# A change to a kernel

A Trainium2 kernel in raw Bass for eight cores. Each change is traced through the code before it is run; then its result is given, and at the end why.

## The inputs

From the reference program:

~~~python
kernel_name = 'mk_seq_postln_d1_jaxref_1024_0c76b8'
def setup_inputs(seed: int = 0):
    np.random.seed(seed)
    _w = jnp.asarray
    def _L0_attn_setup():
        import jax, jax.numpy as jnp
        import numpy as np
        B, S, D = (4, 2048, 1024)
        DK, DV = (1024, 1024)
        key = jax.random.key(seed)
        ks = jax.random.split(key, 5)
        x = jax.random.normal(ks[0], (B, S, D), dtype=jnp.float32)
        scale = 1.0 / np.sqrt(D)
        Wq = jax.random.normal(ks[1], (D, DK), dtype=jnp.float32) * scale
        Wk = jax.random.normal(ks[2], (D, DK), dtype=jnp.float32) * scale
        Wv = jax.random.normal(ks[3], (D, DV), dtype=jnp.float32) * scale
        Wo = jax.random.normal(ks[4], (DV, DV), dtype=jnp.float32) * (1.0 / np.sqrt(DV))
        return {'x': x, 'Wq': Wq, 'Wk': Wk, 'Wv': Wv, 'Wo': Wo}
    _L0_attn_in = _L0_attn_setup()
    def _L0_ffn_setup():
        import jax, jax.numpy as jnp
        import numpy as np
        EMBED_DIM = 1024
        HIDDEN_DIM = 4096
        NUM_EXPERTS = 8
        TOP_K = 2
        key = jax.random.key(seed)
        ks = jax.random.split(key, 4)
        std1 = float(np.sqrt(2.0 / EMBED_DIM))
        std2 = float(np.sqrt(2.0 / HIDDEN_DIM))
        x = jax.random.normal(ks[0], (1, 2048, EMBED_DIM), dtype=jnp.float32)
        w_router = jax.random.normal(ks[1], (EMBED_DIM, NUM_EXPERTS), dtype=jnp.float32) * 0.02
        w1 = jax.random.normal(ks[2], (NUM_EXPERTS, EMBED_DIM, HIDDEN_DIM), dtype=jnp.float32) * std1
        b1 = jnp.zeros((NUM_EXPERTS, HIDDEN_DIM), dtype=jnp.float32)
        w2 = jax.random.normal(ks[3], (NUM_EXPERTS, HIDDEN_DIM, EMBED_DIM), dtype=jnp.float32) * std2
        b2 = jnp.zeros((NUM_EXPERTS, EMBED_DIM), dtype=jnp.float32)
        return {'x': x, 'w_router': w_router, 'w1': w1, 'b1': b1, 'w2': w2, 'b2': b2}
    _L0_ffn_in = _L0_ffn_setup()
    _d = {
        "L0_attn_x": _L0_attn_in["x"],
        "L0_attn_Wq": _L0_attn_in["Wq"],
        "L0_attn_Wk": _L0_attn_in["Wk"],
        "L0_attn_Wv": _L0_attn_in["Wv"],
        "L0_attn_Wo": _L0_attn_in["Wo"],
        "L0_ffn_w_router": _L0_ffn_in["w_router"],
        "L0_ffn_w1": _L0_ffn_in["w1"],
        "L0_ffn_b1": _L0_ffn_in["b1"],
        "L0_ffn_w2": _L0_ffn_in["w2"],
        "L0_ffn_b2": _L0_ffn_in["b2"],
    }
    _x0 = _d["L0_attn_x"]
    _d["L0_attn_x"] = jax.random.normal(jax.random.fold_in(jax.random.key(seed), 1), (8, 4096, 1024), dtype=_x0.dtype)
    del _x0
    return _d
~~~

## The kernel

This version passes the check below. Parts that the changes do not touch are left out, as marked.

~~~python
import numpy as np
import ml_dtypes
import concourse.bass as bass
import concourse.mybir as mybir
from concourse.bass_utils import run_bass_kernel_spmd
F32 = mybir.dt.float32
BF16 = mybir.dt.bfloat16
U32 = mybir.dt.uint32
AF = mybir.ActivationFunctionType
ALU = mybir.AluOpType
AX = mybir.AxisListType
S = 4096
DM = 1024
DH = 4096
NE = 8
DC = DM // 128
HC = DH // 128
NT = S // 128
NG = NT // 2
NEG = -1.0e30
EPS = 1e-5
STAGES = [(12, 4), (8, 2), (7, 1)]
NS = sum(n for n, _ in STAGES)
NBIG = STAGES[0][0]
W2KEEP = 6
NW2D = HC - 4 * W2KEEP
CONV_FLIGHT = 3
def blocks_of(qt):
    return qt // 4 + 1
def blocks_before(qt):
    return sum(blocks_of(t) for t in range(qt))
def strips_of(g):
    return g // 2 + 1
def strips_before(g):
    return sum(strips_of(i) for i in range(g))
def build_nc():
    nc = bass.Bass("TRN2", target_bir_lowering=False)
    T, V, A, G, SP = nc.tensor, nc.vector, nc.scalar, nc.gpsimd, nc.sync
    def dram_in(name, shape):
        return nc.dram_tensor(name, shape, F32, kind="ExternalInput").ap()
    def dram(name, shape, dt):
        return nc.dram_tensor(name, shape, dt, kind="Internal").ap()
# ... lines 43 to 47 left out
    wr_h = dram_in("wr", [DM, NE])
    w1_h = dram_in("w1", [NE, DM, DH])
    b1_h = dram_in("b1", [NE, DH])
    w2_h = dram_in("w2", [NE, DH, DM])
    b2_h = dram_in("b2", [NE, DM])
    y_h = nc.dram_tensor("y", [S, DM], F32, kind="ExternalOutput").ap()
# ... lines 54 to 56 left out
    x1_h = dram("x1_dram", [S, DM], BF16)
    list_h = dram("places", [NE * S, 2], U32)
    og_h = dram("og", [2 * S, DM], BF16)
    f32 = np.float32
    ar = np.arange
    eye_c = nc.inline_tensor(np.eye(128, dtype=ml_dtypes.bfloat16), "eyec")
    eye8_c = nc.inline_tensor(np.eye(8, dtype=f32), "eye8c")
    tri_c = nc.inline_tensor(np.where(ar(128)[None, :] <= ar(128)[:, None], 0.0, NEG)
                             .astype(ml_dtypes.bfloat16), "tric")
    before_c = nc.inline_tensor(np.triu(np.ones((128, 128)), 1).astype(ml_dtypes.bfloat16), "beforec")
    ones_c = nc.inline_tensor(np.ones((128, 128), dtype=ml_dtypes.bfloat16), "onesc")
    sacc_c = nc.inline_tensor(np.tile(32.0 * ar(8), (128, 1)).astype(ml_dtypes.bfloat16), "saccc")
    none_c = nc.inline_tensor(np.full((128, 512), 1 << 24, dtype=np.uint32), "nonec")
    token = (128 * ar(NT)[None, :] + ar(128)[:, None])[:, :, None]
    tok_c = nc.inline_tensor(np.stack([np.broadcast_to(token, (128, NT, 2)),
                                       2 * token + ar(2)[None, None, :]], -1)
                             .reshape(128, NT * 4).astype(np.uint32), "tokc")
    rows = lambda v: np.tile(np.asarray(v, f32).reshape(1, -1), (128, 1))
    parts = [
# ... lines 76 to 83 left out
        ("e99", rows(ar(8) - 99.0)),
        ("p4", (128.0 * ar(4)[None, :] + ar(128)[:, None]).astype(f32)),
        ("p", ar(128)[:, None].astype(f32)),
        ("eps", np.full((128, 1), EPS, f32)),
        ("pw2", (128.0 * ar(4 * W2KEEP, HC)[None, :] + ar(128)[:, None]).astype(f32)),
        ("pw1", (ar(4)[:, None] + 512.0 * ar(8)[None, :]).reshape(1, 32) + 4.0 * ar(128)[:, None]),
    ]
    at, col = {}, 0
    for n, a in parts:
        at[n] = slice(col, col + a.shape[1])
        col += a.shape[1]
    cst_c = nc.inline_tensor(np.concatenate([a.astype(f32) for _, a in parts], 1), "cstc")
    def sem(name):
        return nc.alloc_semaphore(name)
    def sbt(name, shape, dt):
        return nc.alloc_sbuf_tensor(name, shape, dt)
# ... lines 100 to 102 left out
    before = sbt("before", [128, 128], BF16)
    ones = sbt("ones", [128, 128], BF16)
    cst = sbt("cst", [128, col], F32)
# ... lines 106 to 128 left out
    def attention_memory():
        with nc.sbuf_tensor("x_tm", [128, NT, DM], BF16) as x_tm, \
                nc.sbuf_tensor("xT", [128, 8, DC, 512], BF16) as xT, \
                nc.sbuf_tensor("wvo", [128, DC, DM], BF16) as wvo:
            def prep():
                with nc.sbuf_tensor("wa", [128, DC, DM], BF16) as wa, \
                        nc.sbuf_tensor("wkq", [128, 2 * DC, DM], BF16) as wkq:
                    return wa, wkq
            def loop():
                with nc.sbuf_tensor("row", [128, 3, S], BF16) as row, \
                        nc.sbuf_tensor("pT", [128, 2, 4, 256], BF16) as pT, \
                        nc.sbuf_tensor("uT", [128, DC, 256], BF16) as uT, \
                        nc.sbuf_tensor("xr32", [128, 2, DM], F32) as xr32, \
                        nc.sbuf_tensor("x1t", [128, 2, DM], BF16) as x1t, \
                        nc.sbuf_tensor("x1T", [128, 2, DC, 128], BF16) as x1T, \
                        nc.sbuf_tensor("gq_sb", [128, 2, DC, 256], BF16) as gq:
                    return row, pT, uT, xr32, x1t, x1T, gq
# ... lines 146 to 149 left out
    wk_raw, wqT = wkq[:, 0:DC, :], wkq[:, DC:2 * DC, :]
    def flat(ap):
        return ap.rearrange("p a b c -> p (a b c)")
    wv_raw = flat(xT[:, 2:4]).rearrange("p (a b) -> p a b", b=DM)
    wo_raw = flat(xT[:, 4:6]).rearrange("p (a b) -> p a b", b=DM)
# ... lines 155 to 160 left out
    def expert_memory():
        with nc.sbuf_tensor("hT", [128, HC, 512], BF16) as hT, \
                nc.sbuf_tensor("w1_sb", [128, 4, DC, 1024], BF16) as w1, \
                nc.sbuf_tensor("w2_sb", [128, 8, 4, DM], BF16) as w2, \
                nc.sbuf_tensor("idx", [128, NS, 4], U32) as idx, \
                nc.sbuf_tensor("lst", [128, NS, 4, 2], U32) as lst, \
                nc.sbuf_tensor("widx", [128, NS], U32) as widx, \
                nc.sbuf_tensor("w1idx", [128, NBIG, 4, DC], U32) as w1idx, \
                nc.sbuf_tensor("w2idx", [128, NS, NW2D], U32) as w2idx, \
                nc.sbuf_tensor("ohj", [128, NS, NE], F32) as ohj, \
                nc.sbuf_tensor("b1x", [128, HC, NE], F32) as b1x, \
                nc.sbuf_tensor("b1j", [128, 2, HC], F32) as b1j, \
                nc.sbuf_tensor("xr_sb", [128, 4, DM], BF16) as xr, \
                nc.sbuf_tensor("xgT", [128, DC, 512], BF16) as xgT, \
                nc.sbuf_tensor("orow", [128, 4, DM], BF16) as orow, \
                nc.sbuf_tensor("wT", [24, S], BF16) as wT:
            return hT, w1, w2, idx, lst, widx, w1idx, w2idx, ohj, b1x, b1j, xr, xgT, orow, wT
    (hT, w1, w2, idx, lst, widx, w1idx, w2idx, ohj, b1x, b1j, xr, xgT, orow, wT) = expert_memory()
    scratch = hT[:].rearrange("p a b -> p (a b)").bitcast(F32)
    scol = 0
    def cut(*shape):
        nonlocal scol
        n = int(np.prod(shape))
        ap = scratch[:, scol:scol + n]
        scol += n
        if len(shape) == 2:
            ap = ap.rearrange("p (a b) -> p a b", b=shape[1])
        return ap
    mt_n = cut(8)
    mt_T = cut(8, 32)
    mt_left = cut(8)
    mt_done = cut(8)
    mt_full = cut(8)
    mt_rest = cut(8)
    mt_m = cut(8, 16)
    mt_from = cut(8)
    mt_cnt = cut(8)
    mt_v = cut(32)
    mt_hi = cut(32)
    mt_lo = cut(32)
    mt_u = cut(32)
    mt_t = cut(32)
    mt_ge = cut(12, 32)
    mt_M = cut(12, 32)
    mt_base = cut(NS)
    mt_end = cut(NS)
    mt_e = cut(NS + 1)
    mt_oe = cut(12, 8)
    mt_idx = cut(NS, 4)
    mt_pen = cut(NS, 4)
    mt_same = cut(NS)
    mt_w = cut(NS)
    mt_w1 = cut(NBIG, 32)
    mt_w2 = cut(NS, NW2D)
    mt_w24 = cut(NT * 12).bitcast(BF16).rearrange("p (t e) -> p t e", e=24)
    NCB = 8
    c_x1 = w1[:].rearrange("p a b c -> p (a b c)").rearrange("p (a b) -> p a b", b=DM)
    cbuf = w2[:].rearrange("p a b c -> p (a b c)")
    c_ab = cbuf[:, 0:2 * NCB * DM].rearrange("p (a k b) -> p a k b", k=2, b=DM)
    c_y = cbuf[:, 2 * NCB * DM:2 * NCB * DM + 6 * DM].bitcast(F32).rearrange("p (a b) -> p a b", b=DM)
    c_d = cbuf[:, 2 * NCB * DM + 6 * DM:2 * NCB * DM + 6 * DM + 512].rearrange("p (a b) -> p a b", b=128)
    bS = nc.alloc_psum_tensor("bS", [128, 2, 512], F32)
    bT = nc.alloc_psum_tensor("bT", [128, 512], F32)
    bR = nc.alloc_psum_tensor("bR", [128, 512], F32)
    bU = nc.alloc_psum_tensor("bU", [128, 4, 512], F32)
# ... lines 226 to 230 left out
    def hidden_bank(k, c):
        b = c % 5 if c < HC - 3 else c - (HC - 3)
        return bH[b] if b < 3 else bU[:, 2 * (tiles_before[k] % 2) + b - 3, :]
    def hidden_before(k, c):
        if c < 3:
            return HC * (k - 1) + HC - 3 + c + 1 if k else 0
        if c < 5:
            return HC * (k - 1) + HC - 3 if k else 0
        return HC * k + (c - 5 if c < HC - 3 else c - 4) + 1
    def c_sum(t):
        return bS[:] if t % 3 == 2 else bU[:, 2 * (t % 3):2 * (t % 3) + 2, :]
    s_const = sem("consts_in")
    s_wr = sem("wr_in")
# ... lines 244 to 286 left out
    s_meta = sem("dve_big_slots_table")
    s_meta2 = sem("dve_slot_table")
    s_w24 = sem("dve_w24")
    s_wT = sem("pe_wT")
# ... lines 291 to 315 left out
    TR = ([("wq", c) for c in range(8)] + [("wk", c) for c in range(8)] +
          [("wv", c) for c in range(8)] + [("x", t) for t in range(NT)])
    MM = ([("a", c, h) for c in range(8) for h in range(2)] +
# ... lines 319 to 322 left out
    def copied(count, even):
        return (count + 1) // 2 if even else count // 2
    def tr_source(k):
        kind, c = k
        if kind == "x":
            return lambda d: x_tm[:, c, d * 128:(d + 1) * 128]
        src = {"wq": wa, "wk": wk_raw, "wv": wv_raw}[kind]
        return lambda d: src[:, c, d * 128:(d + 1) * 128]
    def tr_target(k):
        kind, c = k
        if kind == "x":
            return xT[:, c // 4, :, (c % 4) * 128:(c % 4 + 1) * 128]
        dst = {"wq": wqT, "wk": wkT, "wv": wvT}[kind]
        return dst[:, :, c * 128:(c + 1) * 128]
    def mm_target(k):
        kind, c, h = k
        if kind == "g":
            return gst[:, c % 4, h, :]
        return {"a": wa, "vo": wvo}[kind][:, c, h * 512:(h + 1) * 512]
    tiles = [m for n, m in STAGES for _ in range(n)]
    tiles_before = [sum(tiles[:i]) for i in range(NS + 1)]
    def pe_program():
        def transposes(k):
            i = tr_at[k]
            if i >= 4:
                T.wait_ge(s_trA if i % 2 == 0 else s_trV, copied(i - 3, i % 2 == 0))
            src = tr_source(k)
            for d in range(8):
                ins = T.transpose(bU16[:, i % 4, d * 128:(d + 1) * 128], src(d), eye[:])
            ins.then_inc(s_tr, 1)
        def product(k, left, right):
            i = mm_at[k]
            if i >= 2:
                T.wait_ge(s_mmA if i % 2 == 0 else s_mmV, copied(i - 1, i % 2 == 0))
            for d in range(DC):
                ins = T.matmul(bS[:, i % 2, :], left(d), right(d), start=(d == 0),
                               stop=(d == DC - 1))
            ins.then_inc(s_mm, 1)
        def all_copied(count):
            T.wait_ge(s_trA, copied(count, True))
            T.wait_ge(s_trV, copied(count, False))
        def all_products_out(count):
            T.wait_ge(s_mmA, copied(count, True))
            T.wait_ge(s_mmV, copied(count, False))
        T.wait_ge(s_const, 16 * 9)
        for c in range(HC):
            ins = T.transpose(bT[:, c * 8:(c + 1) * 8], b1raw[0:8, c * 128:(c + 1) * 128], eye8[:])
        ins.then_inc(s_b1, 1)
# ... lines 371 to 401 left out
        def scores(qt, first=0, last=8):
            if qt % 2 == 0 and first == 0:
                T.wait_ge(s_gq[(qt // 2) % 2], 16 * (qt // 4 + 1))
            for b in range(first, min(last, blocks_of(qt))):
# ... lines 406 to 447 left out
        def x1_transposes(qt):
            T.wait_ge(s_x1, qt + 1)
            if qt % 2 == 0:
                T.wait_ge(s_pos, qt // 2)
            else:
                T.wait_ge(s_R1a, qt)
            for d in range(DC):
                ins = T.transpose(bR16[:, d * 128:(d + 1) * 128],
                                  x1t[:, qt % 2, d * 128:(d + 1) * 128], eye[:])
            ins.then_inc(s_R1, 1)
        def logits(g):
            T.wait_ge(s_R1a, 2 * g + 2)
            for t in range(2):
                for d in range(DC):
                    ins = T.matmul(bR[:, t * 8:(t + 1) * 8], x1T[:, t, d, :], wr_sb[:, d, :],
                                   start=(d == 0), stop=(d == DC - 1))
            ins.then_inc(s_R2, 1)
        def ranks(g):
            T.wait_ge(s_sel, g + 1)
            for t in range(2):
                o = bR[:, 16 + t * 8:24 + t * 8]
                T.matmul(o, before[:], sel[:, t, :], start=True, stop=False)
                if t:
                    T.matmul(o, ones[:], sel[:, 0, :], start=False, stop=False)
                ins = T.matmul(o, ones[:], sacc[:], start=False, stop=True)
            ins.then_inc(s_R3, 1)
        def attention_out(g):
            T.wait_ge(s_Ua, g + 1)
            T.wait_ge(s_Uv, g + 1)
            for t in range(2):
                for h in range(2):
                    for d in range(DC):
                        ins = T.matmul(bU[:, 2 * t + h, :], uT[:, d, t * 128:(t + 1) * 128],
                                       wvo[:, d, h * 512:(h + 1) * 512], start=(d == 0),
                                       stop=(d == DC - 1))
                ins.then_inc(s_O, 1)
# ... lines 484 to 519 left out
        ins.then_inc(s_wT, 1)
        def rows_transposes(k, i):
            m = tiles_before[k] + i
            if i == 0:
                T.wait_ge(s_xr, 16 * tiles_before[k + 1])
            if m >= 1:
                T.wait_ge(s_Xv, m)
            for d in range(DC):
                ins = T.transpose(bX16[:, d * 128:(d + 1) * 128],
                                  xr[:, i, d * 128:(d + 1) * 128], eye[:])
            ins.then_inc(s_X, 1)
        def hidden(k):
            n = 128 * tiles[k]
            T.wait_ge(s_Xv, tiles_before[k + 1])
            for c in range(HC):
                i = HC * k + c
                if c % 8 == 0:
                    T.wait_ge(s_w1[c // 8], w1_count(k))
                if hidden_before(k, c):
                    T.wait_ge(s_gelu, hidden_before(k, c))
                if c == 3 and tiles_before[k] >= 2:
                    T.wait_ge(s_Fv, tiles_before[k] - 1)
                for d in range(DC):
                    ins = T.matmul(hidden_bank(k, c)[:, 0:n],
                                   w1[:, c // 8, d, (c % 8) * 128:(c % 8 + 1) * 128],
                                   xgT[:, d, 0:n], start=(d == 0), stop=(d == DC - 1))
                ins.then_inc(s_h, 1)
        def expert_out(k, i):
            m = tiles_before[k] + i
            if m >= 2:
                T.wait_ge(s_Fv, m - 1)
            for c in range(HC):
                if i == 0:
                    T.wait_ge(s_gelu, HC * k + max(c, HC - 4) + 1)
                    if c % 4 == 0:
                        T.wait_ge(s_w2[c // 4], 16 * (k + 1) * (1 if c // 4 < W2KEEP else 4))
                for h in range(2):
                    ins = T.matmul(bU[:, 2 * (m % 2) + h, :], hT[:, c, i * 128:(i + 1) * 128],
                                   w2[:, c // 4, c % 4, h * 512:(h + 1) * 512],
                                   start=(c == 0), stop=(c == HC - 1))
                if i == tiles[k] - 1 and c % 4 == 3 and c < HC - 1:
                    ins.then_inc(s_w2f, 1)
            ins.then_inc(s_F, 1)
        T.wait_ge(s_meta, 1)
        T.wait_ge(s_wTa, 1)
        for i in range(tiles[0]):
            rows_transposes(0, i)
        for k in range(NS):
            hidden(k)
            for i in range(tiles[k]):
                if k + 1 < NS and i < tiles[k + 1]:
                    rows_transposes(k + 1, i)
                expert_out(k, i)
        T.wait_ge(s_Fv, tiles_before[NS])
        for t in range(NT):
            if t % 8 == 0:
                T.wait_ge(s_cx[t // 8], 16)
            T.wait_ge(s_ca[t % NCB], 16 * (t // NCB + 1))
            T.wait_ge(s_cd, t + 1)
            if t >= 3:
                T.wait_ge(s_cy, t - 2)
            for h in range(2):
                o = c_sum(t)[:, h, :]
                hs = slice(h * 512, (h + 1) * 512)
                T.matmul(o, eye[:], c_x1[:, t, hs], start=True, stop=False)
                T.matmul(o, c_d[:, 2 * (t % 2), :], c_ab[:, t % NCB, 0, hs], start=False, stop=False)
# ... lines 586 to 588 left out
    def w1_count(k):
        return 16 * (DC * min(k + 1, NBIG) + max(0, k + 1 - NBIG))
    def dve_program():
        vv = 0
        def own(ins):
            nonlocal vv
            ins.then_inc(s_own, 1)
            vv += 1
            V.wait_ge(s_own, vv)
        V.wait_ge(s_const, 16 * 9)
        V.wait_ge(s_b1, 1)
        V.tensor_copy(out=b1T[:].rearrange("p a b -> p (a b)"), in_=bT[:, 0:HC * NE]).then_inc(s_b1v, 1)
        own(V.tensor_copy(out=b2cut[:, 0, :], in_=b2raw))
        own(V.tensor_sub(b2raw, b2raw, b2cut[:, 0, :]))
        own(V.tensor_copy(out=b2cut[:, 1, :], in_=b2raw))
        own(V.tensor_sub(b2raw, b2raw, b2cut[:, 1, :]))
        V.tensor_copy(out=b2cut[:, 2, :], in_=b2raw).then_inc(s_b2v, 1)
        def copy_transposes(k):
            i = tr_at[k]
            if i % 2 == 1:
                V.wait_ge(s_tr, i + 1)
                V.tensor_copy(out=tr_target(k),
                              in_=bU16[:, i % 4, :].rearrange("p (a b) -> p a b", b=128)
                              ).then_inc(s_trV, 1)
        def product_out(k):
            i = mm_at[k]
            if i % 2 == 1:
# ... lines 616 to 618 left out
                if k[0] != "g":
                    V.tensor_copy(out=mm_target(k), in_=bS[:, i % 2, :]).then_inc(s_mmV, 1)
                else:
                    if k[1] >= 4 and k[2] == 1:
                        V.wait_ge(s_gst[k[1] % 4], 32 * (k[1] // 4))
                    V.tensor_scalar_mul(mm_target(k), bS[:, i % 2, :], 1.0 / 32.0
# ... lines 625 to 654 left out
        def sum_out(g):
            V.wait_ge(s_PV, strips_before(g + 1))
            V.tensor_copy(out=uT[:, 4:8, :].rearrange("p a b -> p (a b)"),
                          in_=bU[:, 2:4, :].rearrange("p a b -> p (a b)")).then_inc(s_Uv, 1)
# ... lines 659 to 674 left out
        def positions(g):
            V.wait_ge(s_R3, g + 1)
            rk = bR[:, 16:32].rearrange("p (a b) -> p a b", b=8)
            V.tensor_tensor(out=tmp[:, :, 0, :], in0=oh[:, :, 0, :], in1=rk, op=ALU.mult)
            own(V.tensor_tensor(out=tmp[:, :, 1, :], in0=oh[:, :, 1, :], in1=rk, op=ALU.mult))
            own(V.tensor_reduce(out=posf[:], in_=tmp[:], axis=AX.X, op=ALU.add))
            own(V.tensor_copy(out=pos[:, 2 * g:2 * g + 2, :], in_=posf[:]))
            own(V.tensor_add(sacc[:], sacc[:], sel[:, 0, :]))
            V.tensor_add(sacc[:], sacc[:], sel[:, 1, :]).then_inc(s_pos, 1)
        def weights(g):
            V.wait_ge(s_p8, g + 1)
            own(V.tensor_reduce(out=sm[:, 0:2], in_=p8[:], axis=AX.X, op=ALU.add))
            own(V.reciprocal(sm[:, 2:4], sm[:, 0:2]))
            w = wts[:, 2 * g:2 * g + 2, :]
            own(V.tensor_tensor(out=w, in0=p8[:, :, 0:2],
                                in1=sm[:, 2:4].unsqueeze(2).to_broadcast([128, 2, 2]), op=ALU.mult))
            own(V.tensor_tensor(out=tmp[:].rearrange("p a b c -> p (a b) c"),
                                in0=oh[:].rearrange("p a b c -> p (a b) c"),
                                in1=w.rearrange("p a b -> p (a b)").unsqueeze(2)
                                .to_broadcast([128, 4, 8]), op=ALU.mult))
            own(V.tensor_add(w8[:, 2 * g:2 * g + 2, :], tmp[:, :, 0, :], tmp[:, :, 1, :]))
        def layer_norm(g):
            for t in range(2):
# ... lines 698 to 701 left out
                V.scalar_tensor_tensor(
                    out=xr32[:, t, :], in0=bU[:, 2 * t:2 * t + 2, :].rearrange("p a b -> p (a b)"),
                    scalar=sm[:, 0:1], in1=xr32[:, t, :], op0=ALU.mult,
                    op1=ALU.add).then_inc(s_Ov, 1)
                V.wait_ge(s_Ov, qt + 1)
                V.bn_stats(bst[:, t, 0:6], xr32[:, t, 0:512])
                own(V.bn_stats(bst[:, t, 6:12], xr32[:, t, 512:1024]))
                V.bn_aggr(mv[:, t, :], bst[:, t, :]).then_inc(s_var, 1)
            for t in range(2):
# ... lines 711 to 715 left out
                V.tensor_scalar(out=x1t[:, qt % 2, :], in0=xr32[:, t, :],
                                scalar1=mv[:, t, 0:1], scalar2=rstd[:, t, 1:2],
                                op0=ALU.subtract, op1=ALU.mult).then_inc(s_x1, 1)
        scores_out(0)
        scores_out(1)
        for i in range(4):
            V.wait_ge(s_gst[i], 32 * 2)
        for g in range(NG + 1):
# ... lines 724 to 737 left out
            if g < NG:
                layer_norm(g)
        def bc(ap, n):
            return ap.unsqueeze(1).to_broadcast([128, n, ap.shape[-1]])
        V.tensor_scalar(out=lst[:].rearrange("p a b c -> p (a b c)"),
                        in0=cst[:, 0:1].to_broadcast([128, NS * 8]), scalar1=0.0, scalar2=1.0e6,
                        op0=ALU.mult, op1=ALU.add)
        V.memset(xr[:, 3, :], 0.0)
        V.memset(mt_e[:, 0:1], -1.0)
        V.memset(mt_done, 0.0)
        V.wait_ge(s_cnt, 1)
        V.tensor_copy(out=mt_cnt, in_=bR[:, 0:8])
        own(V.tensor_tensor(out=mt_n, in0=bR[:, 0:8], in1=cst[:, at["base"]][:, 0:8],
                            op=ALU.subtract))
        own(V.tensor_tensor(out=mt_T, in0=mt_n.unsqueeze(2).to_broadcast([128, 8, 32]),
                            in1=bc(cst[:, at["thr"]], 8), op=ALU.is_ge))
        own(V.tensor_reduce(out=mt_left, in_=mt_T, axis=AX.X, op=ALU.add))
        def by_class(ap):
            return ap.rearrange("p (a b) -> p a b", b=8)
        j0 = 0
        for stage, (n, m) in enumerate(STAGES):
            ne = 8 * m
            js = slice(j0, j0 + n)
            v, hi, lo, u = mt_v[:, 0:ne], mt_hi[:, 0:ne], mt_lo[:, 0:ne], mt_u[:, 0:ne]
            ge, M = mt_ge[:, 0:n, 0:ne], mt_M[:, 0:n, 0:ne]
            if m > 1:
                mult = cst[:, at["m4" if m == 4 else "m2"]]
                mm = mt_m[:, :, 0:32 // m]
                own(V.tensor_tensor(out=mm, in0=mt_left.unsqueeze(2).to_broadcast([128, 8, 32 // m]),
                                    in1=bc(mult, 8), op=ALU.is_ge))
                own(V.tensor_reduce(out=mt_full, in_=mm, axis=AX.X, op=ALU.add))
                V.tensor_copy(out=v[:, 0:8], in_=mt_full)
                own(V.scalar_tensor_tensor(out=mt_rest, in0=mt_full, scalar=-float(m), in1=mt_left,
                                           op0=ALU.mult, op1=ALU.add))
                sizes = cst[:, at["size"]][:, 8 * (5 - m):32]
                own(V.tensor_tensor(out=by_class(v[:, 8:ne]), in0=bc(mt_rest, m - 1),
                                    in1=by_class(sizes), op=ALU.is_equal))
            else:
                own(V.tensor_copy(out=v, in_=mt_left))
            own(V.tensor_tensor_scan(out=hi, data0=cst[:, at["one"]][:, 0:ne], data1=v, initial=0.0,
                                     op0=ALU.mult, op1=ALU.add))
            V.scalar_tensor_tensor(out=mt_from, in0=mt_done, scalar=128.0,
                                   in1=cst[:, at["base"]][:, 0:8], op0=ALU.mult, op1=ALU.add)
            own(V.tensor_sub(lo, hi, v))
            V.tensor_copy(out=u[:, 0:8], in_=mt_from)
            if m > 1:
                V.scalar_tensor_tensor(out=by_class(u[:, 8:ne]), in0=bc(mt_full, m - 1),
                                       scalar=128.0 * m, in1=bc(mt_from, m - 1), op0=ALU.mult,
                                       op1=ALU.add)
            jj = cst[:, at["j"]][:, 0:n].unsqueeze(2).to_broadcast([128, n, ne])
            V.tensor_tensor(out=ge, in0=jj, in1=bc(lo, n), op=ALU.is_ge)
            own(V.tensor_tensor(out=M, in0=jj, in1=bc(hi, n), op=ALU.is_lt))
            V.scalar_tensor_tensor(out=u, in0=lo, scalar=-128.0 * m, in1=u, op0=ALU.mult,
                                   op1=ALU.add)
            own(V.tensor_tensor(out=M, in0=ge, in1=M, op=ALU.mult))
            V.tensor_reduce(out=ohj[:, js, :], in_=M.rearrange("p j (a e) -> p j e a", e=8),
                            axis=AX.X, op=ALU.add)
            own(V.tensor_tensor(out=ge, in0=M, in1=bc(u, n), op=ALU.mult))
            own(V.tensor_reduce(out=mt_base[:, js], in_=ge, axis=AX.X, op=ALU.add))
            oe = mt_oe[:, 0:n, :]
            own(V.tensor_tensor(out=oe, in0=ohj[:, js, :], in1=bc(cst[:, at["e99"]], n),
                                op=ALU.mult))
            es = slice(j0 + 1, j0 + n + 1)
            own(V.tensor_reduce(out=mt_e[:, es], in_=oe, axis=AX.X, op=ALU.add))
            own(V.tensor_scalar_add(mt_e[:, es], mt_e[:, es], 99.0))
            own(V.tensor_tensor(out=mt_same[:, js], in0=mt_e[:, es], in1=mt_e[:, js],
                                op=ALU.is_equal))
            V.tensor_scalar(out=mt_w[:, js], in0=mt_e[:, es], scalar1=128.0,
                            scalar2=cst[:, at["p"]], op0=ALU.mult, op1=ALU.add)
            own(V.tensor_scalar_mul(mt_same[:, js], mt_same[:, js], 1.0e6))
            own(V.tensor_add(mt_w[:, js], mt_w[:, js], mt_same[:, js]))
            V.tensor_copy(out=widx[:, js], in_=mt_w[:, js])
            w2j = mt_w2[:, js, :]
            own(V.scalar_tensor_tensor(
                out=w2j, in0=mt_e[:, es].unsqueeze(2).to_broadcast([128, n, NW2D]),
                scalar=float(DH), in1=bc(cst[:, at["pw2"]], n), op0=ALU.mult, op1=ALU.add))
            own(V.tensor_tensor(out=w2j, in0=w2j,
                                in1=mt_same[:, js].unsqueeze(2).to_broadcast([128, n, NW2D]),
                                op=ALU.add))
            V.tensor_copy(out=w2idx[:, js, :], in_=w2j)
            own(V.tensor_tensor(out=oe, in0=ohj[:, js, :], in1=bc(mt_cnt, n), op=ALU.mult))
            V.tensor_reduce(out=mt_end[:, js], in_=oe, axis=AX.X, op=ALU.add)
            own(V.scalar_tensor_tensor(out=mt_base[:, js], in0=cst[:, at["j"]][:, 0:n],
                                       scalar=128.0 * m, in1=mt_base[:, js], op0=ALU.mult,
                                       op1=ALU.add))
            ix, pen = mt_idx[:, js, 0:m], mt_pen[:, js, 0:m]
            own(V.tensor_tensor(out=ix, in0=mt_base[:, js].unsqueeze(2).to_broadcast([128, n, m]),
                                in1=bc(cst[:, at["p4"]][:, 0:m], n), op=ALU.add))
            own(V.tensor_tensor(out=pen, in0=ix,
                                in1=mt_end[:, js].unsqueeze(2).to_broadcast([128, n, m]),
                                op=ALU.is_ge))
            own(V.scalar_tensor_tensor(out=ix, in0=pen, scalar=1.0e6, in1=ix, op0=ALU.mult,
                                       op1=ALU.add))
            if stage == 0:
                V.tensor_copy(out=idx[:, js, 0:m], in_=ix)
                own(V.scalar_tensor_tensor(
                    out=mt_w1, in0=mt_e[:, es].unsqueeze(2).to_broadcast([128, n, 32]),
                    scalar=4096.0, in1=bc(cst[:, at["pw1"]], n), op0=ALU.mult, op1=ALU.add))
                own(V.tensor_tensor(out=mt_w1, in0=mt_w1,
                                    in1=mt_same[:, js].unsqueeze(2).to_broadcast([128, n, 32]),
                                    op=ALU.add))
                V.tensor_copy(out=w1idx[:].rearrange("p a b c -> p a (b c)"), in_=mt_w1
                              ).then_inc(s_meta, 1)
                V.tensor_copy(out=mt_w24.rearrange("p t (a e) -> p t a e", e=8),
                              in_=w8[:].unsqueeze(2).to_broadcast([128, NT, 3, 8])
                              ).then_inc(s_w24, 1)
            elif stage == 1:
                V.tensor_copy(out=idx[:, js, 0:m], in_=ix)
            else:
                V.tensor_copy(out=idx[:, js, 0:m], in_=ix).then_inc(s_meta2, 1)
            if stage < len(STAGES) - 1:
                t = mt_t[:, 0:ne]
                V.tensor_scalar_min(hi, hi, float(n))
                own(V.tensor_scalar_min(lo, lo, float(n)))
                own(V.tensor_sub(t, hi, lo))
                own(V.tensor_tensor(out=t, in0=t, in1=cst[:, at["size"]][:, 8 * (4 - m):32],
                                    op=ALU.mult))
                own(V.tensor_reduce(out=mt_rest, in_=t.rearrange("p (a b) -> p b a", b=8),
                                    axis=AX.X, op=ALU.add))
                V.tensor_sub(mt_left, mt_left, mt_rest)
                own(V.tensor_add(mt_done, mt_done, mt_rest))
            j0 += n
        def slot_bias(k):
            if k >= 1:
                V.wait_ge(s_b1j, k)
            own(V.tensor_tensor(out=b1x[:], in0=b1T[:],
                                in1=ohj[:, k, :].unsqueeze(1).to_broadcast([128, HC, 8]),
                                op=ALU.mult))
            if k >= 2:
                V.wait_ge(s_gelu, HC * (k - 1))
            V.tensor_reduce(out=b1j[:, k % 2, :], in_=b1x[:], axis=AX.X,
                            op=ALU.add).then_inc(s_b1j, 1)
        def rows_out(k, i):
            V.wait_ge(s_X, tiles_before[k] + i + 1)
            V.tensor_copy(out=xgT[:, :, i * 128:(i + 1) * 128],
                          in_=bX16.rearrange("p (a b) -> p a b", b=128)).then_inc(s_Xv, 1)
        def expert_rows(k, i):
            m = tiles_before[k] + i
            V.wait_ge(s_F, m + 1)
            if m >= 4:
                V.wait_ge(s_og[m % 4], 16 * (m // 4))
            V.tensor_copy(out=orow[:, m % 4, :],
                          in_=bU[:, 2 * (m % 2):2 * (m % 2) + 2, :].rearrange("p a b -> p (a b)")
                          ).then_inc(s_Fv, 1)
        slot_bias(0)
        for i in range(tiles[0]):
            rows_out(0, i)
        for k in range(NS):
            if k + 1 < NS:
                slot_bias(k + 1)
            for i in range(tiles[k]):
                if k + 1 < NS and i < tiles[k + 1]:
                    rows_out(k + 1, i)
                expert_rows(k, i)
        def c_stats(t):
            b = t % 2
            o = c_sum(t)
            V.wait_ge(s_C, t + 1)
            V.bn_stats(bst[:, b, 0:6], o[:, 0, :])
            own(V.bn_stats(bst[:, b, 6:12], o[:, 1, :]))
            V.bn_aggr(mv[:, b, :], bst[:, b, :]).then_inc(s_cvar, 1)
        def c_norm(t):
            b = t % 2
            V.wait_ge(s_crstd, t + 1)
            V.wait_ge(s_cvar, t + 1)
            if t >= 3:
                V.wait_ge(s_y[t % 3], 16 * (t // 3))
            V.tensor_scalar(out=c_y[:, t % 3, :], in0=c_sum(t).rearrange("p a b -> p (a b)"),
                            scalar1=mv[:, b, 0:1], scalar2=rstd[:, b, 1:2], op0=ALU.subtract,
                            op1=ALU.mult).then_inc(s_cy, 1)
        c_stats(0)
        for t in range(NT):
# ... lines 910 to 912 left out
    def act_program():
        def copy_transposes(k):
            i = tr_at[k]
            if i % 2 == 0:
                A.wait_ge(s_tr, i + 1)
                A.copy(out=tr_target(k),
                       in_=bU16[:, i % 4, :].rearrange("p (a b) -> p a b", b=128)
                       ).then_inc(s_trA, 1)
        def product_out(k):
            i = mm_at[k]
            if i % 2 == 0:
                A.wait_ge(s_mm, i + 1)
                if i == 16:
                    A.wait_ge(s_bo, 16 * 3)
                if k[0] != "g":
                    A.copy(out=mm_target(k), in_=bS[:, i % 2, :]).then_inc(s_mmA, 1)
                else:
                    if k[1] >= 4 and k[2] == 0:
                        A.wait_ge(s_gst[k[1] % 4], 32 * (k[1] // 4))
                    A.mul(mm_target(k), bS[:, i % 2, :], 1.0 / 32.0).then_inc(s_mmA, 1)
        def g_in(g):
            if g >= 2:
                A.wait_ge(s_S, blocks_before(2 * g - 2))
            A.dma_start(out=gq[:, g % 2], in_=g_h[g]).then_inc(s_gq[g % 2], 16)
# ... lines 937 to 953 left out
        def row_exp(qt):
            n = (qt + 1) * 128
            A.wait_ge(s_max, qt + 1)
            A.activation(out=row[:, qt % 3, 0:n], in_=row[:, qt % 3, 0:n], func=AF.Exp,
                         bias=nm[:, qt % 4:qt % 4 + 1],
                         accum_out=lsum[:, qt % 4:qt % 4 + 1]).then_inc(s_exp, 1)
# ... lines 960 to 972 left out
        def sum_out(g):
            A.wait_ge(s_PV, strips_before(g + 1))
            A.copy(out=uT[:, 0:4, :].rearrange("p a b -> p (a b)"),
                   in_=bU[:, 0:2, :].rearrange("p a b -> p (a b)")).then_inc(s_Ua, 1)
        def x1T_out(qt):
            A.wait_ge(s_R1, qt + 1)
            A.copy(out=x1T[:, qt % 2], in_=bR16.rearrange("p (a b) -> p a b", b=128)
                   ).then_inc(s_R1a, 1)
        def norms(g):
            for t in range(2):
                qt = 2 * g + t
                A.wait_ge(s_var, qt + 1)
                A.activation(out=rstd[:, t, 0:1], in_=mv[:, t, 1:2], func=AF.Ln,
                             bias=cst[:, at["eps"]]).then_inc(s_ln, 1)
                A.wait_ge(s_ln, qt + 1)
                A.activation(out=rstd[:, t, 1:2], in_=rstd[:, t, 0:1], func=AF.Exp,
                             scale=-0.5).then_inc(s_rstd, 1)
# ... lines 990 to 1038 left out
    def c_norm(t):
        b = t % 2
        A.wait_ge(s_cvar, t + 1)
        A.activation(out=rstd[:, b, 0:1], in_=mv[:, b, 1:2], func=AF.Ln,
                     bias=cst[:, at["eps"]]).then_inc(s_cln, 1)
        A.wait_ge(s_cln, t + 1)
        A.activation(out=rstd[:, b, 1:2], in_=rstd[:, b, 0:1], func=AF.Exp,
                     scale=-0.5).then_inc(s_crstd, 1)
    def pool_program():
# ... lines 1048 to 1058 left out
        def convert_w2(i):
            e, q = i // W2KEEP, i % W2KEEP
            if i >= CONV_FLIGHT:
                G.wait_ge(s_conv2[i % CONV_FLIGHT], 16 * (i // CONV_FLIGHT))
            G.dma_start(out=w2t[q][e * 128:(e + 1) * 128, :].rearrange("p (c d) -> p c d", d=DM),
                        in_=w2_h[e, q * 512:(q + 1) * 512, :].rearrange("(c p) d -> p c d", p=128)
                        ).then_inc(s_conv2[i % CONV_FLIGHT], 16)
        def convert_w1(i):
            e, q = i // 4, i % 4
            if i >= 2:
                G.wait_ge(s_conv1[i % 2], 16 * (i // 2))
            G.dma_start(out=w1t[q][e * 128:(e + 1) * 128, :].rearrange("p (c h) -> p c h", h=1024),
                        in_=w1_h[e][:, q * 1024:(q + 1) * 1024].rearrange("(c p) h -> p c h", p=128)
                        ).then_inc(s_conv1[i % 2], 16)
# ... lines 1073 to 1077 left out
        for g in range(NG):
# ... lines 1079 to 1082 left out
            for t in range(2):
                qt = 2 * g + t
                for k in range(2):
                    G.indirect_dma_start(
                        out=list_h, out_offset=bass.IndirectOffsetOnAxis(ap=pos[:, qt, k:k + 1], axis=0),
                        in_=tok[:, qt, k, :], in_offset=None).then_inc(s_place, 16)
        for i in range(CONV_FLIGHT):
            G.wait_ge(s_conv2[i], 16 * len(range(i, n_conv, CONV_FLIGHT)))
# ... lines 1091 to 1093 left out
        G.wait_ge(s_meta, 1)
        w1_rows = w1_h.rearrange("e d (q h) -> (e d q) h", q=4)
        last_place = G.to_reg(NE * S - 1)
        last_token = G.to_reg(S - 1)
        last_out = G.to_reg(2 * S - 1)
        last_w1 = G.to_reg(NE * DM * 4 - 1)
        w2_rows = w2_h.rearrange("e h d -> (e h) d")
        last_w2 = G.to_reg(NE * DH - 1)
        last_w = G.to_reg(NE * 128 - 1)
        def list_in(k):
            for i in range(tiles[k]):
                G.indirect_dma_start(
                    out=lst[:, k, i, :], out_offset=None, in_=list_h,
                    in_offset=bass.IndirectOffsetOnAxis(ap=idx[:, k, i:i + 1], axis=0),
                    bounds_check=last_place, oob_is_err=False).then_inc(s_lst[k % 2], 16)
        def rows_in(k):
            G.wait_ge(s_lst[k % 2], 16 * sum(tiles[q] for q in range(k % 2, k + 1, 2)))
            if k >= 1:
                G.wait_ge(s_X, tiles_before[k])
            for i in range(tiles[k]):
                G.indirect_dma_start(
                    out=xr[:, i, :], out_offset=None, in_=x1_h,
                    in_offset=bass.IndirectOffsetOnAxis(ap=lst[:, k, i, 0:1], axis=0),
                    bounds_check=last_token, oob_is_err=False).then_inc(s_xr, 16)
        def w1_in(k, q):
            if k >= 1:
                G.wait_ge(s_h, HC * (k - 1) + 8 * (q + 1))
            if k < NBIG:
                for c in range(DC):
                    G.indirect_dma_start(
                        out=w1[:, q, c, :], out_offset=None, in_=w1_rows,
                        in_offset=bass.IndirectOffsetOnAxis(ap=w1idx[:, k, q, c:c + 1], axis=0),
                        bounds_check=last_w1, oob_is_err=False).then_inc(s_w1[q], 16)
            else:
                G.indirect_dma_start(
                    out=w1[:, q].rearrange("p a b -> p (a b)"), out_offset=None, in_=w1t[q],
                    in_offset=bass.IndirectOffsetOnAxis(ap=widx[:, k:k + 1], axis=0),
                    bounds_check=last_w, oob_is_err=False).then_inc(s_w1[q], 16)
        def w2_in(k):
            for q in range(8):
                if k >= 1:
                    if q < 7:
                        G.wait_ge(s_w2f, 7 * (k - 1) + q + 1)
                    else:
                        G.wait_ge(s_F, tiles_before[k])
                if q >= W2KEEP:
                    for c in range(4):
                        n = 4 * (q - W2KEEP) + c
                        G.indirect_dma_start(
                            out=w2[:, q, c, :], out_offset=None, in_=w2_rows,
                            in_offset=bass.IndirectOffsetOnAxis(ap=w2idx[:, k, n:n + 1], axis=0),
                            bounds_check=last_w2, oob_is_err=False).then_inc(s_w2[q], 16)
                    continue
                G.indirect_dma_start(
                    out=w2[:, q].rearrange("p a b -> p (a b)"), out_offset=None, in_=w2t[q],
                    in_offset=bass.IndirectOffsetOnAxis(ap=widx[:, k:k + 1], axis=0),
                    bounds_check=last_w, oob_is_err=False).then_inc(s_w2[q], 16)
        def rows_back(k):
            for i in range(tiles[k]):
                m = tiles_before[k] + i
                G.wait_ge(s_Fv, m + 1)
                G.indirect_dma_start(
                    out=og_h, out_offset=bass.IndirectOffsetOnAxis(ap=lst[:, k, i, 1:2], axis=0),
                    in_=orow[:, m % 4, :], in_offset=None,
                    bounds_check=last_out, oob_is_err=False).then_inc(s_og[m % 4], 16)
        list_in(0)
        rows_in(0)
        for q in range(4):
            w1_in(0, q)
        list_in(1)
        done = 0
        for k in range(NS):
            if k == 1:
                G.wait_ge(s_meta2, 1)
            if k + 2 < NS:
                list_in(k + 2)
# ... lines 1170 to 1172 left out
            if k >= 1:
                rows_back(k - 1)
            if k + 1 == NBIG:
                for i in range(2):
                    G.wait_ge(s_conv1[i], 16 * 16)
            if k + 1 < NS:
                for q in range(4):
                    w1_in(k + 1, q)
            for i in range(done, min(32, 3 * (k + 1))):
                convert_w1(i)
            done = min(32, 3 * (k + 1))
        rows_back(NS - 1)
    def sp_program():
        for dst, src in ((eye, eye_c), (eye8, eye8_c), (tri, tri_c), (before, before_c),
                         (ones, ones_c), (sacc, sacc_c), (cst, cst_c)):
            SP.dma_start(out=dst[:], in_=src.ap()).then_inc(s_const, 16)
        SP.dma_start(out=tok[:].rearrange("p a b c -> p (a b c)"), in_=tok_c.ap()
                     ).then_inc(s_none, 16)
        SP.dma_start(out=list_h.rearrange("(p n) k -> p (n k)", p=128), in_=none_c.ap()
                     ).then_inc(s_none, 16)
        SP.dma_start(out=b1raw, in_=b1_h).then_inc(s_const, 16)
# ... lines 1194 to 1205 left out
        def x32_in(qt):
            if qt >= 2:
                SP.wait_ge(s_x1, qt - 1)
            SP.dma_start(out=xr32[:, qt % 2, :], in_=x_h[qt * 128:(qt + 1) * 128, :]
                         ).then_inc(s_x32[qt % 2], 16)
        def x1_out(qt):
            SP.wait_ge(s_x1, qt + 1)
            SP.dma_start(out=x1_h[qt * 128:(qt + 1) * 128, :], in_=x1t[:, qt % 2, :]
                         ).then_inc(s_x1o[qt % 2], 16)
# ... lines 1215 to 1217 left out
        for g in range(NG):
            for t in range(2):
                qt = 2 * g + t
                x1_out(qt)
                if qt + 2 < NT:
                    x32_in(qt + 2)
        SP.wait_ge(s_h, HC * NS)
        for i in range(4):
            SP.dma_start(out=c_x1[:, 8 * i:8 * i + 8, :], in_=x1_h[1024 * i:1024 * i + 1024, :]
# ... lines 1227 to 1230 left out
        def c_in(t):
            b = t % NCB
            if t >= NCB:
                SP.wait_ge(s_C, t - NCB + 1)
            SP.dma_start(out=c_ab[:, b], in_=og_h[t * 256:(t + 1) * 256, :]
                         .rearrange("(p k) d -> p k d", k=2)).then_inc(s_ca[b], 16)
# ... lines 1237 to 1252 left out
def kernel(L0_attn_x, L0_attn_Wq, L0_attn_Wk, L0_attn_Wv, L0_attn_Wo,
           L0_ffn_w_router, L0_ffn_w1, L0_ffn_b1, L0_ffn_w2, L0_ffn_b2):
    B = L0_attn_x.shape[0]
# ... lines 1256 to 1275 left out
~~~

## The check

Each version is built for the chip and then run in the instruction-level simulator with its race detector on. The run must end, and the outputs must be finite and agree with the reference within bounds. A version can fail by a data race, a semaphore race, a deadlock, NaN or inf, wrong values, a read of memory that it has not written, or a refusal by the build. The simulator fills memory that was never written with NaN and refuses most reads of bytes that still belong to an earlier tile.

## Change 1, to the kernel above

~~~diff
--- before.py
+++ after.py
@@ -22,6 +22,10 @@
 STAGES = [(12, 4), (8, 2), (7, 1)]
 NS = sum(n for n, _ in STAGES)
 NBIG = STAGES[0][0]
+ORDER = list(range(NBIG))
+for _i in range(4):
+    ORDER += [NBIG + 8 + _i, NBIG + 2 * _i, NBIG + 2 * _i + 1]
+ORDER += list(range(NBIG + 12, NS))
 W2KEEP = 6
 NW2D = HC - 4 * W2KEEP
 CONV_FLIGHT = 3
@@ -210,6 +214,7 @@
     mt_pen = cut(NS, 4)
     mt_same = cut(NS)
     mt_w = cut(NS)
+    mt_x = cut(NS - NBIG + 1)
     mt_w1 = cut(NBIG, 32)
     mt_w2 = cut(NS, NW2D)
     mt_w24 = cut(NT * 12).bitcast(BF16).rearrange("p (t e) -> p t e", e=24)
@@ -339,7 +344,7 @@
         if kind == "g":
             return gst[:, c % 4, h, :]
         return {"a": wa, "vo": wvo}[kind][:, c, h * 512:(h + 1) * 512]
-    tiles = [m for n, m in STAGES for _ in range(n)]
+    tiles = [[m for n, m in STAGES for _ in range(n)][j] for j in ORDER]
     tiles_before = [sum(tiles[:i]) for i in range(NS + 1)]
     def pe_program():
         def transposes(k):
@@ -754,6 +759,22 @@
         own(V.tensor_reduce(out=mt_left, in_=mt_T, axis=AX.X, op=ALU.add))
         def by_class(ap):
             return ap.rearrange("p (a b) -> p a b", b=8)
+        def weight_rows(ks, e, e_before):
+            n = ks.stop - ks.start
+            own(V.tensor_tensor(out=mt_same[:, ks], in0=e, in1=e_before, op=ALU.is_equal))
+            V.tensor_scalar(out=mt_w[:, ks], in0=e, scalar1=128.0, scalar2=cst[:, at["p"]],
+                            op0=ALU.mult, op1=ALU.add)
+            own(V.tensor_scalar_mul(mt_same[:, ks], mt_same[:, ks], 1.0e6))
+            own(V.tensor_add(mt_w[:, ks], mt_w[:, ks], mt_same[:, ks]))
+            V.tensor_copy(out=widx[:, ks], in_=mt_w[:, ks])
+            w2j = mt_w2[:, ks, :]
+            own(V.scalar_tensor_tensor(
+                out=w2j, in0=e.unsqueeze(2).to_broadcast([128, n, NW2D]),
+                scalar=float(DH), in1=bc(cst[:, at["pw2"]], n), op0=ALU.mult, op1=ALU.add))
+            own(V.tensor_tensor(out=w2j, in0=w2j,
+                                in1=mt_same[:, ks].unsqueeze(2).to_broadcast([128, n, NW2D]),
+                                op=ALU.add))
+            return V.tensor_copy(out=w2idx[:, ks, :], in_=w2j)
         j0 = 0
         for stage, (n, m) in enumerate(STAGES):
             ne = 8 * m
@@ -800,21 +821,8 @@
             es = slice(j0 + 1, j0 + n + 1)
             own(V.tensor_reduce(out=mt_e[:, es], in_=oe, axis=AX.X, op=ALU.add))
             own(V.tensor_scalar_add(mt_e[:, es], mt_e[:, es], 99.0))
-            own(V.tensor_tensor(out=mt_same[:, js], in0=mt_e[:, es], in1=mt_e[:, js],
-                                op=ALU.is_equal))
-            V.tensor_scalar(out=mt_w[:, js], in0=mt_e[:, es], scalar1=128.0,
-                            scalar2=cst[:, at["p"]], op0=ALU.mult, op1=ALU.add)
-            own(V.tensor_scalar_mul(mt_same[:, js], mt_same[:, js], 1.0e6))
-            own(V.tensor_add(mt_w[:, js], mt_w[:, js], mt_same[:, js]))
-            V.tensor_copy(out=widx[:, js], in_=mt_w[:, js])
-            w2j = mt_w2[:, js, :]
-            own(V.scalar_tensor_tensor(
-                out=w2j, in0=mt_e[:, es].unsqueeze(2).to_broadcast([128, n, NW2D]),
-                scalar=float(DH), in1=bc(cst[:, at["pw2"]], n), op0=ALU.mult, op1=ALU.add))
-            own(V.tensor_tensor(out=w2j, in0=w2j,
-                                in1=mt_same[:, js].unsqueeze(2).to_broadcast([128, n, NW2D]),
-                                op=ALU.add))
-            V.tensor_copy(out=w2idx[:, js, :], in_=w2j)
+            if stage == 0:
+                weight_rows(js, mt_e[:, es], mt_e[:, js])
             own(V.tensor_tensor(out=oe, in0=ohj[:, js, :], in1=bc(mt_cnt, n), op=ALU.mult))
             V.tensor_reduce(out=mt_end[:, js], in_=oe, axis=AX.X, op=ALU.add)
             own(V.scalar_tensor_tensor(out=mt_base[:, js], in0=cst[:, at["j"]][:, 0:n],
@@ -844,7 +852,14 @@
             elif stage == 1:
                 V.tensor_copy(out=idx[:, js, 0:m], in_=ix)
             else:
-                V.tensor_copy(out=idx[:, js, 0:m], in_=ix).then_inc(s_meta2, 1)
+                V.tensor_copy(out=idx[:, js, 0:m], in_=ix)
+                V.tensor_copy(out=mt_x[:, 0:1], in_=mt_e[:, NBIG:NBIG + 1])
+                x3 = mt_x[:, 1:13].rearrange("p (a b) -> p a b", b=3)
+                V.tensor_copy(out=x3[:, :, 0], in_=mt_e[:, NBIG + 9:NBIG + 13])
+                V.tensor_copy(out=x3[:, :, 1:3], in_=mt_e[:, NBIG + 1:NBIG + 9]
+                              .rearrange("p (a b) -> p a b", b=2))
+                own(V.tensor_copy(out=mt_x[:, 13:16], in_=mt_e[:, NBIG + 13:NS + 1]))
+                weight_rows(slice(NBIG, NS), mt_x[:, 1:16], mt_x[:, 0:15]).then_inc(s_meta2, 1)
             if stage < len(STAGES) - 1:
                 t = mt_t[:, 0:ne]
                 V.tensor_scalar_min(hi, hi, float(n))
@@ -861,7 +876,7 @@
             if k >= 1:
                 V.wait_ge(s_b1j, k)
             own(V.tensor_tensor(out=b1x[:], in0=b1T[:],
-                                in1=ohj[:, k, :].unsqueeze(1).to_broadcast([128, HC, 8]),
+                                in1=ohj[:, ORDER[k], :].unsqueeze(1).to_broadcast([128, HC, 8]),
                                 op=ALU.mult))
             if k >= 2:
                 V.wait_ge(s_gelu, HC * (k - 1))
@@ -1103,8 +1118,8 @@
         def list_in(k):
             for i in range(tiles[k]):
                 G.indirect_dma_start(
-                    out=lst[:, k, i, :], out_offset=None, in_=list_h,
-                    in_offset=bass.IndirectOffsetOnAxis(ap=idx[:, k, i:i + 1], axis=0),
+                    out=lst[:, ORDER[k], i, :], out_offset=None, in_=list_h,
+                    in_offset=bass.IndirectOffsetOnAxis(ap=idx[:, ORDER[k], i:i + 1], axis=0),
                     bounds_check=last_place, oob_is_err=False).then_inc(s_lst[k % 2], 16)
         def rows_in(k):
             G.wait_ge(s_lst[k % 2], 16 * sum(tiles[q] for q in range(k % 2, k + 1, 2)))
@@ -1113,7 +1128,7 @@
             for i in range(tiles[k]):
                 G.indirect_dma_start(
                     out=xr[:, i, :], out_offset=None, in_=x1_h,
-                    in_offset=bass.IndirectOffsetOnAxis(ap=lst[:, k, i, 0:1], axis=0),
+                    in_offset=bass.IndirectOffsetOnAxis(ap=lst[:, ORDER[k], i, 0:1], axis=0),
                     bounds_check=last_token, oob_is_err=False).then_inc(s_xr, 16)
         def w1_in(k, q):
             if k >= 1:
@@ -1153,7 +1168,7 @@
                 m = tiles_before[k] + i
                 G.wait_ge(s_Fv, m + 1)
                 G.indirect_dma_start(
-                    out=og_h, out_offset=bass.IndirectOffsetOnAxis(ap=lst[:, k, i, 1:2], axis=0),
+                    out=og_h, out_offset=bass.IndirectOffsetOnAxis(ap=lst[:, ORDER[k], i, 1:2], axis=0),
                     in_=orow[:, m % 4, :], in_offset=None,
                     bounds_check=last_out, oob_is_err=False).then_inc(s_og[m % 4], 16)
         list_in(0)
~~~

### Trace

1. Hunks in the diff's order.
- `ORDER`: a permutation of slot numbers, placed after `NBIG`.
- `mt_x = cut(NS - NBIG + 1)`: 16 fp32 columns of the scratch over `hT`; later cuts move by 16.
- `tiles`: now indexed by position through `ORDER`; `tiles_before` follows, as does every count built on either one (`s_xr`, `s_X`, `s_Xv`, `s_F`, `s_Fv`, `s_og`, `s_lst`).
- `weight_rows`: the old code for `mt_same`, `mt_w`, `widx`, `mt_w2`, `w2idx`, made a function.
- The stage body: calls it only for stage 0.
- The last stage: fills `mt_x` in position order, calls `weight_rows(slice(12, 27), ...)`, and moves `s_meta2` to the last copy.
- `slot_bias`, `list_in`, `rows_in`, `rows_back`: `ohj`, `idx` and `lst` indexed by `ORDER[k]`.

2. `ORDER` by hand. NBIG = 12, NS = 27. It begins 0..11. Then _i=0 gives 20, 12, 13; _i=1 gives 21, 14, 15; _i=2 gives 22, 16, 17; _i=3 gives 23, 18, 19. `range(24, 27)` adds 24, 25, 26. That is 12 + 12 + 3 = 27 entries, each slot once. Slots 0..11 have 4 tiles, 12..19 have 2, 20..26 have 1.

So `tiles` by position is 4 twelve times, then 1, 2, 2, 1, 2, 2, 1, 2, 2, 1, 2, 2, 1, 1, 1. The sum is 48 + 16 + 7 = 71, as before. `tiles_before[12]` = 48, [13] = 49, [14] = 51, [15] = 53, [16] = 54. The earlier list never rose from one entry to the next; this one rises from 1 to 2 at position 13 (again at 16, 19 and 22).

3. Scratch space: `hT` holds 32 * 512 bf16 = 32768 bytes per partition, 8192 fp32 columns. The cuts: 440 to `mt_cnt`, 160 for the five 32s, 768, 54, 28, 96, 216, 54, 16 new, 384, 216, 384. The total is 2816, well inside.

4. Does `mt_x` hold the right experts? `mt_e` column j+1 holds slot j. `mt_x[:, 0:1]` takes column 12, slot 11, the predecessor of position 12. `x3[:, :, 0]` takes columns 21..24, slots 20..23. `x3[:, :, 1:3]` takes columns 13..20 in pairs, slots 12..19. Columns 13..15 of `mt_x` take `mt_e` 25..27, slots 24..26. This matches `ORDER`. All 16 columns are written before `weight_rows` reads 1:16 and 0:15. The last copy is wrapped in `own`, and the Vector queue is strict FIFO, so the copies in front of it have gone through too. `mt_e[:, es]` of stage 2 was itself finished under `own(V.tensor_scalar_add(...))`. The data are fp32 SBUF slices with shapes [128,1], [128,4], [128,4,2] and [128,3], ordinary Vector operands.

5. Do consumers get `widx` and `w2idx` late enough? In `weight_rows` the `widx` copy precedes two `own` instructions, and the `w2idx` copy carries `s_meta2`. For stage 0 these copies precede the `s_meta` increment by many owned instructions. Pool waits `G.wait_ge(s_meta2, 1)` at k == 1. The first index needed from positions 12 and up is in `list_in(12)`, at k = 10, and `w1_in(12, q)` at k = 11. Both come after it.

6. Is `lst` coherent? `list_in`, `rows_in` and `rows_back` all use `lst[:, ORDER[k], ...]`, with i below `tiles[k]`, the tile count of slot `ORDER[k]`. For position 12, slot 20, only column 0 is used and `idx[:, 20, 0:1]` is what stage 2 wrote. For position 13, slot 12, columns 0..1 are used and stage 1 wrote `idx[:, 12, 0:2]`. `ohj[:, ORDER[k], :]` agrees.

7. Now the loops that walk from one position to the next, which the diff leaves alone. On the PE:
`for i in range(tiles[k]):` / `if k + 1 < NS and i < tiles[k + 1]: rows_transposes(k + 1, i)` / `expert_out(k, i)`.
The transposes for position k+1 are issued only for i below both `tiles[k]` and `tiles[k + 1]`. Does every tile of k+1 get a transpose?
- k = 0: tiles 4 and 4, i = 0..3, all issued.
- k = 11: tiles 4 and 1, i = 0 issues `rows_transposes(12, 0)`, the only one needed. `s_X` reaches 49.
- k = 12: tiles 1 and 2. The loop runs for i = 0 only, so `rows_transposes(13, 0)` is issued and `rows_transposes(13, 1)` never is. `s_X` reaches 50.
No other printed line issues transposes for positions past 0.

8. Does the Vector side make up for it? Its loop has the same form: `for i in range(tiles[k]):` / `if k + 1 < NS and i < tiles[k + 1]: rows_out(k + 1, i)` / `expert_rows(k, i)`. At k = 12 it issues `rows_out(13, 0)` alone, which waits `s_X` >= 50 and raises `s_Xv` to 50. `rows_out(13, 1)` is absent.

9. What waits for the missing tile? `hidden(13)` on PE begins `T.wait_ge(s_Xv, tiles_before[k + 1])`, that is 51. The value stands at 50. Can Vector raise it further? After `expert_rows(12, 0)` it enters k = 13: `slot_bias(14)` waits `s_b1j` >= 14 (its own earlier increments) and `s_gelu` >= 32 * 13, which `hidden(12)` allows once the scalar engine has done its gelus. Then `rows_out(14, 0)` waits `s_X` >= 51 + 0 + 1 = 52. `s_X` is raised only by PE, which is stuck in front of `hidden(13)` at 50. PE waits for Vector's 51st copy, Vector waits for PE's 52nd transpose, and neither follows. This holds for any routing and any timing, since the counts are static.

10. Does anything fail before position 12? Positions 0..11 keep the old 4-tile counts, lists and waits, and `weight_rows` for stage 0 gives the same numbers. `rows_in(13)` issues two gathers, so `s_xr` does reach 16 * 51 and `rows_transposes(13, 0)` runs. `hidden_bank` at `tiles_before` = 49 picks banks 2 and 3 of `bU`, guarded by `s_Fv` >= 48, which covers tile 47, the previous user. No race shows there. Lines 1170 to 1172 in `pool_program`, the gelu loop in `act_program`, and parts of `sp_program` are left out; none can increment `s_Xv` for Vector on the printed evidence, and the finding does not rest on them.

11. Weighing. The reorder itself is consistent in `idx`, `lst`, `ohj`, `widx` and `w2idx`. The fault is that the interleaved loops assume a non-increasing tile count, and `tiles[13]` = 2 follows `tiles[12]` = 1. The second tile of position 13 is neither transposed nor copied, so `s_Xv` stops at 50 while PE waits for 51. The forecast is a hang at position 13, certain on every schedule, with no earlier fault found.

Verdict before the run: it deadlocks (chance of passing: 3 in 100).

### Result

The version deadlocked.

~~~text
DeadlockException: Deadlock detected!
simulate(): machine quiescent with 5 timeline(s) still parked — deadlock:
  Core 0: PE waits for DVE, DVE waits for PE.
  Core 0: PE is stuck at I-14947 (EventSemaphore, just before kernel.py:548): dve_xgT_out (Sem174) is 50 and must be >= 51. DVE I-23682 (TensorCopy, kernel.py:887) would add 1, but comes 1 instruction after I-23681, where DVE is stuck; 16 more instructions would add to it.
  Core 0: DVE is stuck at I-23681 (EventSemaphore, just before kernel.py:887): pe_rows_transposed (Sem173) is 50 and must be >= 52. PE I-15250 (Matmult, kernel.py:533) would add 1, but comes 303 instructions after I-14947, where PE is stuck; 16 more instructions would add to it.
  Core 0: PL is stuck at I-28138 (EventSemaphore, just before kernel.py:1129): pe_rows_transposed (Sem173) is 50 and must be >= 51. PE I-15250 (Matmult, kernel.py:533) would add 1, but comes 303 instructions after I-14947, where PE is stuck; 16 more instructions would add to it.
  Core 0: SP is stuck at I-28836 (EventSemaphore, just before kernel.py:1241): pe_hidden (Sem187) is 416 and must be >= 864. PE I-14957 (Matmult, kernel.py:548) would add 1, but comes 10 instructions after I-14947, where PE is stuck; 447 more instructions would add to it.
  Core 0: ACT is stuck at I-25718 (EventSemaphore, just before kernel.py:1041): pe_hidden (Sem187) is 416 and must be >= 417. PE I-14957 (Matmult, kernel.py:548) would add 1, but comes 10 instructions after I-14947, where PE is stuck; 447 more instructions would add to it.
~~~

## Trying a fix

Steps 7 to 9 found it: dve_xgT_out stands at 50 where PE needs 51, and pe_rows_transposed at 50 where DVE needs 52. Both interleaved loops must reach `tiles[k + 1]`, in the same order; the other waits follow from this cycle.

~~~diff
--- before.py
+++ after.py
@@ -572,8 +572,9 @@
         for k in range(NS):
             hidden(k)
-            for i in range(tiles[k]):
+            for i in range(max(tiles[k:k + 2])):
                 if k + 1 < NS and i < tiles[k + 1]:
                     rows_transposes(k + 1, i)
-                expert_out(k, i)
+                if i < tiles[k]:
+                    expert_out(k, i)
         T.wait_ge(s_Fv, tiles_before[NS])
         for t in range(NT):
@@ -901,8 +902,9 @@
             if k + 1 < NS:
                 slot_bias(k + 1)
-            for i in range(tiles[k]):
+            for i in range(max(tiles[k:k + 2])):
                 if k + 1 < NS and i < tiles[k + 1]:
                     rows_out(k + 1, i)
-                expert_rows(k, i)
+                if i < tiles[k]:
+                    expert_rows(k, i)
         def c_stats(t):
             b = t % 2
~~~

At k = 12 both loops run to i = 1, so `s_X` and `s_Xv` reach 51 before `hidden(13)`; positions 15, 18 and 21 close likewise. The extra transpose waits for the previous copy of its bank, and follows `hidden(12)`, so `xgT` is free. `rows_back(11)` frees the output rows tile 48 needs without waiting for it. The later positions have never run, and the left-out gelu and Pool lines are the remaining risk; it looks small. Chance of passing: 90 in 100.

The patched version passed the check.

The pass confirms that all 27 positions now run to the end in the simulator, with no race in the later ones; the patched version was not run on a chip. The patch cures the fault: it issues the missing transposes and copies and keeps the new slot order. At each rise the second tile comes after the last `expert_out`, so no expert matmuls stand between its transposes and the next `hidden`. The printed code shows no other place to mend.

## Why change 1 failed

A loop over the tiles of position k that also serves one tile of position k + 1 per trip covers them all only if `tiles[k + 1] <= tiles[k]`. Before the change the stages ran in the order 4, 2, 1 tiles, so this held at every step; `ORDER` broke it. The rule comes from the loops' bounds, `range(tiles[k])` and `i < tiles[k + 1]`, and both runs bear it out. A chip would hang as well (not run): the Trainium skill's page on debugging hangs names an unsatisfiable set of semaphore waits as a cause.

The trace in hindsight. The forecast of a deadlock was right, by the real cause. Steps 7 to 9 decided it, and their counts recount and match the message.

Step 2's "(again at 16, 19 and 22)" recounts: positions 12 to 23 hold 1, 2, 2, 1, 2, 2, 1, 2, 2, 1, 2, 2, so the rises are at 13, 16, 19 and 22. Step 3 recounts to 2816 columns. Step 10's `tiles_before` of 49 belongs to position 13.

Step 9 leaned on unprinted gelu lines to bring DVE to its wait; the message, with DVE already parked at `rows_out(14, 0)`, settles that. Nothing failed before position 12, as step 10 held. The patched version's pass agrees with step 11 that the reorder itself is consistent in `idx`, `lst`, `ohj`, `widx` and `w2idx`: none of those lines had to change.

To carry over. When a change reorders work items of unequal size, check every loop that handles item k + 1 inside the loop over item k: sum its trips at each place where the size rises, and compare with the cumulative count that the next wait demands.
